# Transformer decoder layer with self-attention, cross-attention and a routed feed-forward block

A Trainium2 kernel in raw Bass, and a series of changes to it. Each change is traced through the code, then its result is given.

The kernel runs one decoder layer over eight batches of 128 tokens, with each engine following its own instruction stream inside one `nc.Block()`. A prologue transposes and splits the weights into high and low parts, a batch loop does the self-attention and builds cross-attention keys and values, a second phase does the cross-attention in groups of heads, and a last loop over pairs of batches does the feed-forward part. The Tensor engine writes eight PSUM banks, the Scalar engine takes the high part of a result, the Vector engine subtracts to get the low part, and `split3` multiplies with the two parts. GpSimd normalises probabilities, builds block-diagonal keys and computes reciprocal standard deviations. SBUF regions and PSUM banks are reused by hand, and only the named semaphores, the engines' own order and `dve.drain()` order the accesses.

## The inputs

The reference program's inputs, by name, type and shape:

~~~text
x: float32 [8, 128, 512]
ctx_4096: float32 [8, 128, 512]
L0_attn_Wq: float32 [512, 512]
L0_attn_Wk: float32 [128, 512]
L0_attn_Wv: float32 [128, 512]
L0_attn_Wo: float32 [512, 512]
L0_xattn_Wq: float32 [512, 4096]
L0_xattn_Wk: float32 [512, 512]
L0_xattn_Wv: float32 [512, 512]
L0_xattn_Wo: float32 [4096, 512]
L0_ffn_gate_w: float32 [512, 8]
L0_ffn_up_w: float32 [512, 1024]
L0_ffn_down_w: float32 [1024, 512]
L0_ffn_fc1_w: float32 [512, 256]
L0_ffn_fc2_w: float32 [256, 512]
L0_ffn_expert_w: float32 [256, 256]
L0_ffn_ln_gamma: float32 [512]
L0_ffn_ln_beta: float32 [512]
~~~

## The kernel

This version passes the check below. Parts that the changes do not touch are left out, as marked.

~~~python
from contextlib import ExitStack
import numpy as np
import concourse.bass as bass
from concourse import mybir
F32 = mybir.dt.float32
F32R = mybir.dt.float32r
ALU = mybir.AluOpType
ACT = mybir.ActivationFunctionType
AX = mybir.AxisListType
P = 128
NB = 8
D = 512
KC = D // P
EPS = 1e-5
SH, SKV, SD = 32, 8, 16
SG = SH // SKV
S_SCALE = 1.0 / float(np.sqrt(SD))
MASKED = -float(2.0 ** 126)
XH, XKV, XD = 32, 4, 128
XG = XH // XKV
KEYS = 2 * P
X_SCALE = 1.0 / float(np.sqrt(XD))
DUOS = NB * XG // 2
PB = XG // 2
INT, LAT, NE = 1024, 256, 8
IC, LC = INT // P, LAT // P
KB = 1024
def decoder_layer(nc, x, ctx, s_wq, s_wk, s_wv, s_wo, x_wq, x_wk, x_wv, x_wo, gate_w, up_w, down_w,
                  fc1_w, fc2_w, expert_w, gamma, beta, rope, out):
    with ExitStack() as stack:
        def sem(name):
            return stack.enter_context(nc.semaphore(name))
# ... lines 33 to 38 left out
        def sb(name, region, kb, shape, dt=F32):
            return nc.alloc_sbuf_tensor_at(name, [P, *shape], dt, offset=at[region] + int(kb * KB))
        def f32(ap):
            return ap.bitcast(F32)
# ... lines 43 to 94 left out
        VBW = P + SD
# ... lines 96 to 118 left out
        KV = sb("KV", "KV", 0, [3, 1024], F32R)
# ... lines 120 to 136 left out
        F2l = sb("F2l", "Q", 20, [LC, D], F32R)
        HBl = sb("HBl", "Q", 24, [IC, KEYS], F32R)
        EXh = sb("EXh", "KV", 8, [LC, LAT], F32R)
        EXl = sb("EXl", "KV", 10, [LC, LAT], F32R)
        xn3 = sb("xn3", "F", 0, [2, D])
        GTh = sb("GTh", "F", 4, [KC, P], F32R)
        GTl = sb("GTl", "F", 6, [KC, P], F32R)
        gate_raw = sb("gate_raw", "F", 8.5, [KC, NE])
        X3h = sb("X3h", "KV", 0, [KC, KEYS], F32R)
        X3l = sb("X3l", "KV", 4, [KC, KEYS], F32R)
        gam = sb("gam", "WO", 0, [D])
        bet = sb("bet", "WO", 2, [D])
        ysh = sb("ysh", "WO", 12, [2, D])
        yy = sb("yy", "WO", 16, [2, D])
        yo = sb("yo", "WO", 20, [2, D])
        xb = sb("xb", "WO", 24, [2, D])
        lgT = sb("lgT", "WO", 28, [KEYS])
        logits = sb("logits", "WO", 29.25, [2, NE])
        hr = sb("hr", "O", 0, [2, D])
        hq = sb("hq", "O", 4, [2, D])
        LTh = sb("LTh", "O", 8, [LC, KEYS], F32R)
        LTl = sb("LTl", "O", 10, [LC, KEYS], F32R)
        ETh = sb("ETh", "O", 12, [LC, KEYS], F32R)
        ETl = sb("ETl", "O", 14, [LC, KEYS], F32R)
        kv_scratch = nc.dram_tensor("kv_scratch", (XKV, NB, P, 1024), F32, kind="Internal").ap()
        bank = [stack.enter_context(nc.psum_tensor(f"bank{i}", [P, 512], F32)) for i in range(8)]
        def split3(pe, dst, lh, ll, rh, rl, start, stop):
            pe.matmul(dst, lh, rh, start=start, stop=False)
            pe.matmul(dst, lh, rl, start=False, stop=False)
            return pe.matmul(dst, ll, rh, start=False, stop=stop)
        ld_x0, ld_x, ld_q, ld_kv, ld_o, ld_xk, ld_xv, ld_rope, ld_cx, st_kv, st_xt = (sem(n) for n in (
            "ld_x0", "ld_x", "ld_q", "ld_kv", "ld_o", "ld_xk", "ld_xv", "ld_rope", "ld_cx", "st_kv", "st_xt"))
        g_const, g_rstd1, g_rstd, g_kbd, g_norm, g_xw = (sem(n) for n in (
            "g_const", "g_rstd1", "g_rstd", "g_kbd", "g_norm", "g_xw"))
        pe_w, pe_xn, pe_ht, pe_qkv, pe_kvp, pe_qk, pe_s, pe_pt, pe_pv, pe_wo = (sem(n) for n in (
            "pe_w", "pe_xn", "pe_ht", "pe_qkv", "pe_kvp", "pe_qk", "pe_s", "pe_pt", "pe_pv", "pe_wo"))
        a_w, a_xn, a_ht, a_v, a_kvp, a_qk, a_exp, a_pt, a_o = (sem(n) for n in (
            "a_w", "a_xn", "a_ht", "a_v", "a_kvp", "a_qk", "a_exp", "a_pt", "a_o"))
        a_wog, a_xw, v_xw = sem("a_wog"), sem("a_xw"), sem("v_xw")
        v_c, v_w, v_st, v_xn, v_xnl, v_htl, v_rt, v_qr, v_vl, v_kvl, v_qkl, v_kbd, v_mx, v_nb, \
            v_rec, v_ptl, v_ol, v_x2, v_st2, v_xn2 = (sem(n) for n in (
                "v_c", "v_w", "v_st", "v_xn", "v_xnl", "v_htl", "v_rt", "v_qr", "v_vl", "v_kvl",
                "v_qkl", "v_kbd", "v_mx", "v_nb", "v_rec", "v_ptl", "v_ol", "v_x2", "v_st2", "v_xn2"))
        b_ld_first = sem("b_ld_first")
        b_ld = [sem(f"b_ld{i}") for i in range(4)]
        b_kv = [sem(f"b_kv{i}") for i in range(3)]
        b_pe_q, b_pe_s, b_pe_pt, b_pe_pv, b_pe_wo = (sem(n) for n in (
            "b_pe_q", "b_pe_s", "b_pe_pt", "b_pe_pv", "b_pe_wo"))
        b_a_w, b_a_q, b_a_exp, b_a_pt, b_a_o = (sem(n) for n in (
            "b_a_w", "b_a_q", "b_a_exp", "b_a_pt", "b_a_o"))
        b_v_mx, b_v_nb, b_v_rec, b_v_pt, b_v_q, b_v_o, b_v_x = (sem(n) for n in (
            "b_v_mx", "b_v_nb", "b_v_rec", "b_v_pt", "b_v_q", "b_v_o", "b_v_x"))
        b_g_w, b_g_norm = sem("b_g_w"), sem("b_g_norm")
        ld_gate, c_ld, c_out = sem("ld_gate"), sem("c_ld"), [sem("c_out0"), sem("c_out1")]
        c_pe_x, c_pe_g, c_pe_gt, c_pe_h, c_pe_l, c_pe_e, c_pe_y = (sem(n) for n in (
            "c_pe_x", "c_pe_g", "c_pe_gt", "c_pe_h", "c_pe_l", "c_pe_e", "c_pe_y"))
        c_a_x, c_a_g, c_a_hr, c_a_h, c_a_l, c_a_y = (sem(n) for n in (
            "c_a_x", "c_a_g", "c_a_hr", "c_a_h", "c_a_l", "c_a_y"))
        c_v_g0, c_v_st, c_v_xn, c_v_x, c_v_h2, c_v_h, c_v_l, c_v_r, c_v_y, c_v_n = (
            sem(n) for n in ("c_v_g0", "c_v_st", "c_v_xn", "c_v_x", "c_v_h2", "c_v_h", "c_v_l",
                             "c_v_r", "c_v_y", "c_v_n"))
        c_g_r, c_g_xb = sem("c_g_r"), sem("c_g_xb")
        W0 = XG
        WPG = 2 * XG
        ffn_chunks = (
            [(up_w[kc * P:(kc + 1) * P, n * D:(n + 1) * D], UPh[:, kc, n * D:(n + 1) * D],
              UPl[:, kc, n * D:(n + 1) * D]) for kc in range(KC) for n in range(INT // D)]
            + [(fc1_w[c * 2 * P:(c + 1) * 2 * P, :].rearrange("(k p) n -> p k n", p=P),
                F1h[:, 2 * c:2 * c + 2, :], F1l[:, 2 * c:2 * c + 2, :]) for c in range(KC // 2)]
            + [(fc2_w[c * P:(c + 1) * P, :], F2h[:, c, :], F2l[:, c, :]) for c in range(LC)]
            + [(down_w[c * P:(c + 1) * P, :], DNh[:, c, :], DNl[:, c, :]) for c in range(IC)]
            + [(expert_w.rearrange("(k p) n -> p k n", p=P), EXh[:, :, :], EXl[:, :, :])])
        NUP = KC * INT // D
        NFC = KC // 2 + LC
        NF = len(ffn_chunks)
        def wq_src(g, h):
            return x_wq.rearrange("(k p) (h n) -> h p k n", p=P, n=XD)[XG * g + h]
        def wo_src(g, h):
            return x_wo.rearrange("(h p) n -> h p n", p=XD)[XG * g + h]
# ... lines 216 to 235 left out
        WBANK = (2, 3, 4, 5, 6, 7, 4, 5, 6, 7)
        QBANK = (2, 3, 5, 4)
        LN3_STEPS = (22, 24)
        VBANK = (4, 1)
        block = stack.enter_context(nc.Block())
        @block.sync
        def _(sp):
            sp.dma_start(x_res[:, 0, :], x[0]).then_inc(ld_x0, 16)
            sp.dma_start(rope_t[:], rope).then_inc(ld_rope, 16)
            sp.dma_start(rawQ[:], s_wq.rearrange("(m p) n -> p m n", p=P)).then_inc(ld_q, 16)
            sp.dma_start(rawKV[:, 0, :], s_wk).then_inc(ld_kv, 16)
            sp.dma_start(rawKV[:, 1, :], s_wv).then_inc(ld_kv, 16)
            sp.dma_start(rawO[:], s_wo.rearrange("(m p) n -> p m n", p=P)).then_inc(ld_o, 16)
            sp.dma_start(rawXK[:], x_wk.rearrange("(k p) n -> p k n", p=P)).then_inc(ld_xk, 16)
            sp.dma_start(rawXV[:], x_wv.rearrange("(k p) n -> p k n", p=P)).then_inc(ld_xv, 16)
            sp.dma_start(x_res[:, 1:, :], x[1:].rearrange("b t d -> t b d")).then_inc(ld_x, 16)
            sp.dma_start(cx[:], ctx[0]).then_inc(ld_cx, 16)
# ... lines 253 to 259 left out
            def store_kv(b):
                sp.wait_ge(v_kvl, 4 * b + 8)
                sp.dma_start(kv_scratch[:, b].rearrange("g p n -> p g n"), f32(KVst[:])).then_inc(st_kv, 16)
# ... lines 263 to 323 left out
        def _(gp):
# ... lines 325 to 345 left out
            def diagonal_keys(b, ms):
                for m in ms:
                    gp.wait_ge(a_qk, 2 * b + 2)
                    src = f32(KTh[:, m, :]).unsqueeze(1).to_broadcast([P, SG, P])
                    gp.tensor_tensor(Kbdh[:, m, :].rearrange("p (c k) -> p c k", c=SG), src,
                                     bd_mask[:].unsqueeze(2).to_broadcast([P, SG, P]), ALU.mult).then_inc(g_kbd, 1)
            def lo_part(src, count, dst, hi):
                gp.wait_ge(b_a_w, count)
                gp.tensor_tensor(dst, src, f32(hi), ALU.subtract).then_inc(b_g_w, 1)
            def first_wq_lo(h):
                lo_part(raw_first[:, h, :].rearrange("p (k n) -> p k n", k=KC), h + 1, WQl[:, h, :, :], WQh[:, h, :, :])
            def batch(b, last):
                for j in range(SKV):
                    if j == 2 and not last:
                        inv_std1(b + 1)
                    gp.wait_ge(v_rec, SKV * b + j + 1)
                    pj = Pa[:, j % 3, :].rearrange("p (c k) -> p c k", c=SG)
                    gp.tensor_tensor(pj, pj, a_rec[:, SG * j:SG * j + SG].unsqueeze(2).to_broadcast([P, SG, P]),
                                     ALU.mult).then_inc(g_norm, 1)
                if not last:
                    diagonal_keys(b + 1, (0, 1))
                else:
                    first_wq_lo(0)
                    first_wq_lo(1)
                gp.wait_ge(v_st2, b + 1)
                gp.tensor_tensor(rstd[:], var_eps[:], half[:], ALU.pow).then_inc(g_rstd, 1)
                if not last:
                    diagonal_keys(b + 1, (2, 3))
            gp.wait_ge(g_const, 6 + 2 * SD)
            diagonal_keys(0, range(KC))
            gp.wait_ge(a_xw, 1)
            gp.tensor_tensor(XKl[:], rawXK[:], f32(XKh[:]), ALU.subtract).then_inc(g_xw, 1)
            with gp.Fori(0, NB - 1) as b:
                batch(b, False)
            batch(NB - 1, True)
            def norm(g, k):
                gp.wait_ge(b_v_rec, DUOS * g + k + 1)
                pk = Pb[:, k % 4, :, :]
                gp.tensor_tensor(pk, pk, b_rec[:, k % 4, :].unsqueeze(2).to_broadcast([P, 2, KEYS]),
                                 ALU.mult).then_inc(b_g_norm, 1)
            def inv_std(n):
                gp.wait_ge(c_v_st, n)
                gp.tensor_tensor(rstd[:], var_eps[:], half[:], ALU.pow).then_inc(c_g_r, 1)
            for h in range(2, XG):
# ... lines 390 to 408 left out
            def pair(c, last):
                for t in range(2):
                    gp.wait_ge(c_ld, 32)
                    gp.wait_ge(c_v_n, 6 * c + 6)
                    gp.tensor_tensor(xb[:, t, :], x_res[:, 2 * c + t, :], bet[:], ALU.add).then_inc(c_g_xb, 1)
                for t in range(2 if last else 4):
                    inv_std(4 * c + t + 3)
# ... lines 416 to 419 left out
        def _(pe):
            def turn_weights(n):
                for m in range(KC):
                    if n < 4:
                        src = rawQ[:, m, n * P:(n + 1) * P]
                    elif n < 6:
                        kc = 2 * (n - 4) + m // 2
                        src = rawKV[:, m % 2, kc * P:(kc + 1) * P]
                    else:
                        src = rawOg[:, m, (n - 6) * P:(n - 5) * P]
                    op = pe.transpose(bank[WBANK[n]][:, m * P:(m + 1) * P], src, ident[:])
                op.then_inc(pe_w, 1)
            def turn_xn(b):
                pe.wait_ge(v_xn, b + 1)
                for kc in range(KC):
                    op = pe.transpose(bank[0][:, kc * P:(kc + 1) * P], xn[:, kc * P:(kc + 1) * P], ident[:])
                op.then_inc(pe_xn, 1)
            def q_product(kcs):
                for kc in kcs:
                    op = split3(pe, bank[1][:], xnTh[:, kc, :], xnTl[:, kc, :], SQh[:, kc, :], SQl[:, kc, :],
                                kc == 0, kc == KC - 1)
                if KC - 1 in kcs:
                    op.then_inc(pe_qkv, 1)
            def kv_product(kcs):
                for kc in kcs:
                    op = split3(pe, bank[0][:, 0:2 * P], xnTh[:, kc, :], xnTl[:, kc, :], SKVh[:, kc, :],
                                SKVl[:, kc, :], kc == 0, kc == KC - 1)
                if KC - 1 in kcs:
                    op.then_inc(pe_qkv, 1)
# ... lines 449 to 461 left out
            def cross_values(t, kcs):
                for kc in kcs:
                    op = split3(pe, bank[VBANK[t]][:], HTh[:, kc, t * P:(t + 1) * P], HTl[:, kc, t * P:(t + 1) * P],
                                XVh[:, kc, :], XVl[:, kc, :], kc == 0, kc == KC - 1)
                if KC - 1 in kcs:
                    op.then_inc(pe_kvp, 1)
            def cross_keys(n):
# ... lines 469 to 474 left out
                op.then_inc(pe_kvp, 1)
            def scores(b, j):
                bk = bank[2 + j % 3]
                m, r = j // 2, 64 * (j % 2)
                if j >= 3:
                    pe.wait_ge(a_exp, SKV * b + j - 2)
                elif j < 2:
                    pe.wait_ge(v_qkl, 2 * b + 2)
                pe.wait_ge(g_kbd, KC * b + m + 1)
                pe.wait_ge(v_kbd, KC * b + m + 1)
                pe.matmul(bk[:].rearrange("p (c k) -> p c k", c=SG), ident_r[:],
                          mask_r[:].unsqueeze(1).to_broadcast([P, SG, P]), start=True, stop=False)
                rows = slice(r, r + 64)
                split3(pe, bk[:], QTh[rows, m, :], QTl[rows, m, :], Kbdh[rows, m, :], Kbdl[rows, m, :],
                       False, True).then_inc(pe_s, 1)
# ... lines 490 to 497 left out
            def batch(b, last):
# ... lines 499 to 515 left out
                    if j == SKV - 1:
                        op.then_inc(pe_pv, 1)
                for j in range(SKV):
                    turn(j)
                    if j + 3 < SKV:
                        scores(b, j + 3)
                    if j == 5 and not last:
                        kv_product((0, 1))
                    if j == 6 and not last:
                        kv_product((2, 3))
                    if j == 7:
                        pe.wait_ge(v_htl, 2 * b + 1)
                        pe.wait_ge(v_xw, 1)
                        pe.wait_ge(g_xw, 1)
                        cross_values(0, (0,))
                    if j == 1:
                        pe.wait_ge(v_kvl, 4 * b + 4)
                        turn_context(b)
                    if j >= 1:
                        values(j - 1)
                    if j == 1 and not last:
                        turn_xn(b + 1)
                    if j == 3 and not last:
                        pe.wait_ge(v_xnl, b + 2)
                        pe.wait_ge(v_htl, 2 * b + 1)
                        q_product((0, 1))
# ... lines 542 to 568 left out
                    queries(4, 3, 0, QBANK[1])
                else:
                    scores(b + 1, 2)
                pe.wait_ge(v_htl, 2 * b + 2)
                cross_keys(0)
                cross_keys(1)
                cross_values(1, range(KC))
            pe.wait_ge(g_const, 6)
            pe.wait_ge(ld_q, 16)
            for n in range(4):
                turn_weights(n)
            turn_xn(0)
            pe.wait_ge(v_w, 4)
            pe.wait_ge(v_xnl, 1)
            q_product(range(KC))
            pe.wait_ge(ld_kv, 32)
            for n in range(4, 6):
                turn_weights(n)
            pe.wait_ge(v_w, 6)
            kv_product(range(KC))
            pe.wait_ge(a_wog, KC)
            for n in range(6, 10):
                turn_weights(n)
            turn_qk(0, q_first)
            pe.wait_ge(v_c, 4)
            scores(0, 0)
            scores(0, 1)
            pe.wait_ge(v_w, 10)
            scores(0, 2)
            with pe.Fori(0, NB - 1) as b:
                batch(b, False)
            batch(NB - 1, True)
            def scores_b(g, k):
                b, i = k // PB, k % PB
                slot = b % 3
                if i == 0:
                    pe.wait_ge(b_kv[slot], 16 * ((3 if slot < 2 else 2) * g + b // 3 + 1))
                if b % 2 == 0:
                    pe.wait_ge(b_v_q, 4 + 16 * g + 4 * (b // 2) - 4 + i + 1)
                for h in range(2):
                    head = 2 * i + h
# ... lines 610 to 686 left out
            def pair(c, last):
                pe.wait_ge(c_v_x, 2 * c + 2)
                pe.wait_ge(c_v_y, 2 * c + 1)
                for kc in range(KC):
                    op = split3(pe, bank[0][:, 0:KEYS], GTh[:, kc, :], GTl[:, kc, :], X3h[:, kc, :], X3l[:, kc, :],
                                kc == 0, kc == KC - 1)
                op.then_inc(c_pe_g, 1)
                pe.wait_ge(c_v_y, 2 * c + 2)
                for m in range(LC):
                    for kc in range(KC):
                        op = split3(pe, bank[1][:, m * KEYS:(m + 1) * KEYS], F1h[:, kc, m * P:(m + 1) * P],
                                    F1l[:, kc, m * P:(m + 1) * P], X3h[:, kc, :], X3l[:, kc, :], kc == 0, kc == KC - 1)
                op.then_inc(c_pe_l, 1)
                for n in range(IC // 2):
                    for mm in range(2):
                        m = 2 * n + mm
                        for kc in range(KC):
                            op = split3(pe, bank[2 + n][:, mm * KEYS:(mm + 1) * KEYS], UPh[:, kc, m * P:(m + 1) * P],
                                        UPl[:, kc, m * P:(m + 1) * P], X3h[:, kc, :], X3l[:, kc, :],
                                        kc == 0, kc == KC - 1)
                    op.then_inc(c_pe_h, 1)
                    if n == 0:
                        pe.wait_ge(c_a_g, c + 2)
                        for t in range(2):
                            op = pe.transpose(bank[0][:, KEYS + t * P:KEYS + (t + 1) * P],
                                              lgT[:, t * P:(t + 1) * P], ident[:])
                        op.then_inc(c_pe_gt, 1)
                    if n == 1:
                        pe.wait_ge(b_g_w, W0 + WPG * (XKV - 1) + XG + NF)
                        pe.wait_ge(c_v_l, 2 * c + 1)
                        for m in range(LC):
                            for kc in range(LC):
                                op = split3(pe, bank[1][:, m * KEYS:(m + 1) * KEYS], EXh[:, kc, m * P:(m + 1) * P],
                                            EXl[:, kc, m * P:(m + 1) * P], LTh[:, kc, :], LTl[:, kc, :],
                                            kc == 0, kc == LC - 1)
                        op.then_inc(c_pe_e, 1)
                pe.wait_ge(c_v_l, 2 * c + 2)
                pe.wait_ge(c_v_r, c + 1)
                for t in range(2):
                    for kc in range(LC):
                        op = split3(pe, bank[t][:], ETh[:, kc, t * P:(t + 1) * P], ETl[:, kc, t * P:(t + 1) * P],
                                    F2h[:, kc, :], F2l[:, kc, :], kc == 0, kc == LC - 1)
                    op.then_inc(c_pe_y, 1)
                if not last:
                    pe.wait_ge(c_v_h, 4 * c + 2)
                    turn_x3(c + 1)
                pe.wait_ge(b_v_x, NB * XKV + 1)
                for t in range(2):
                    for m in range(IC):
                        if t == 0 and m % 2 == 0:
                            pe.wait_ge(c_v_h, 4 * c + m // 2 + 1)
                        op = split3(pe, bank[6 + t][:], HBh[:, m, t * P:(t + 1) * P], HBl[:, m, t * P:(t + 1) * P],
                                    DNh[:, m, :], DNl[:, m, :], m == 0, m == IC - 1)
                    op.then_inc(c_pe_y, 1)
# ... lines 741 to 744 left out
        def _(act):
            def hi(dst, src):
                return act.activation(dst, src, ACT.Copy)
            def weight_a(n):
                act.wait_ge(pe_w, n + 1)
                if n < 4:
                    dst = SQh[:, n, :]
                elif n < 6:
                    dst = SKVh[:, 2 * (n - 4):2 * (n - 4) + 2, :].rearrange("p k n -> p (k n)")
                else:
                    dst = SOh[:, n - 6, :]
                hi(dst, bank[WBANK[n]][:]).then_inc(a_w, 1)
# ... lines 757 to 795 left out
            def batch(b, last):
                for j in range(SKV):
                    if 3 <= j + 2 < SKV:
                        probs(b, j + 2)
                    act.wait_ge(pe_pt, SKV * b + j + 1)
                    hi(PTah[:, j % 2, :], bank[5 + j % 2][:]).then_inc(a_pt, 1)
                    if j == 1:
                        context_hi(b)
                    if j == 2 and not last:
                        xn_hi(b + 1)
                act.wait_ge(pe_pv, b + 1)
                hi(OTh, bank[7][:]).then_inc(a_o, 1)
                if not last:
                    qk_hi(b + 1)
                    values_hi(b + 1)
                else:
                    for h in range(6):
                        first_wq(h)
                act.wait_ge(st_kv, 16 * b + 16)
                cross_values_hi(b, 0)
                latents_hi(b)
                if not last:
                    probs(b + 1, 0)
                    probs(b + 1, 1)
                cross_keys_hi(b, 0)
                if not last:
                    probs(b + 1, 2)
                cross_keys_hi(b, 1)
                cross_values_hi(b, 1)
# ... lines 825 to 830 left out
            for m in range(KC):
                act.activation(rawOg[:, m, :].rearrange("p (g j d) -> p g j d", g=SG, j=SKV),
                               rawO[:, m, :].rearrange("p (j g d) -> p g j d", j=SKV, g=SG),
                               ACT.Copy).then_inc(a_wog, 1)
            act.wait_ge(ld_xk, 16)
            hi(XKh[:], rawXK[:]).then_inc(a_xw, 1)
            qk_hi(0)
            for n in range(6, 10):
# ... lines 839 to 841 left out
            act.wait_ge(ld_xv, 16)
            hi(XVh[:], rawXV[:]).then_inc(a_xw, 1)
            for j in range(3):
                probs(0, j)
# ... lines 846 to 872 left out
            act.wait_ge(c_v_g0, 2)
            hi(GTh[:, :, 0:NE], gate_raw[:]).then_inc(c_a_g, 1)
            def outputs(g, k):
                act.wait_ge(b_pe_pv, DUOS * g + k + 1)
# ... lines 877 to 909 left out
            def x3_hi(c):
                for t in range(2):
                    act.wait_ge(c_pe_x, 2 * c + t + 1)
                    hi(X3h[:, :, t * P:(t + 1) * P],
                       bank[2 + t][:].rearrange("p (k n) -> p k n", k=KC)).then_inc(c_a_x, 1)
            def pair(c, last):
                act.wait_ge(c_pe_g, c + 1)
                hi(lgT[:], bank[0][:, 0:KEYS]).then_inc(c_a_g, 1)
                act.wait_ge(c_pe_l, c + 1)
                hi(LTh[:].rearrange("p m n -> p (m n)"), bank[1][:]).then_inc(c_a_l, 1)
                for n in range(IC // 2):
                    act.wait_ge(c_pe_h, 4 * c + n + 1)
                    act.activation(hr[:, n % 2, :], bank[2 + n][:], ACT.Relu).then_inc(c_a_hr, 1)
                    if n == 2:
                        act.wait_ge(c_pe_e, c + 1)
                        hi(ETh[:].rearrange("p m n -> p (m n)"), bank[1][:]).then_inc(c_a_l, 1)
                    act.wait_ge(c_v_h2, 4 * c + n + 1)
                    hi(HBh[:, 2 * n:2 * n + 2, :].rearrange("p m n -> p (m n)"), hq[:, n % 2, :]).then_inc(c_a_h, 1)
                if not last:
                    x3_hi(c + 1)
                for t in range(2):
                    act.wait_ge(c_pe_y, 4 * c + 3 + t)
                    hi(ysh[:, t, :], bank[6 + t][:]).then_inc(c_a_y, 1)
            x3_hi(0)
            with act.Fori(0, NB // 2 - 1) as c:
                pair(c, False)
            pair(NB // 2 - 1, True)
        @block.vector
        def _(dve):
            def lo(dst, src, hi_part):
                return dve.tensor_tensor(dst, src, f32(hi_part), ALU.subtract)
            dve.memset(f32(Vbdh[:]), 0.0).then_inc(v_c, 1)
            dve.memset(f32(Vbdl[:]), 0.0).then_inc(v_c, 1)
            dve.wait_ge(g_const, 6)
            dve.tensor_copy(ident_r[:], ident[:]).then_inc(v_c, 1)
            dve.tensor_copy(mask_r[:], mask_f[:]).then_inc(v_c, 1)
            def ln1_stats(b):
                dve.drain()
                dve.bn_stats(stats1[:], x_res[:, b, :])
                dve.drain()
                dve.bn_aggr(mv1[:], stats1[:])
                dve.drain()
                dve.tensor_scalar(var1[:], mv1[:, 1:2], EPS, None, ALU.add).then_inc(v_st, 1)
            def weight_a(n):
                dve.wait_ge(a_w, n + 1)
                if n < 4:
                    dst, h = SQl[:, n, :], SQh[:, n, :]
                elif n < 6:
                    dst = SKVl[:, 2 * (n - 4):2 * (n - 4) + 2, :].rearrange("p k n -> p (k n)")
                    h = SKVh[:, 2 * (n - 4):2 * (n - 4) + 2, :].rearrange("p k n -> p (k n)")
                else:
                    dst, h = SOl[:, n - 6, :], SOh[:, n - 6, :]
                lo(dst, bank[WBANK[n]][:], h).then_inc(v_w, 1)
            def norm_stats(src, sem_st):
                dve.drain()
                dve.bn_stats(stats[:], src)
                dve.drain()
                dve.bn_aggr(mv[:], stats[:])
                dve.drain()
                dve.tensor_scalar(var_eps[:], mv[:, 1:2], EPS, None, ALU.add).then_inc(sem_st, 1)
            cosf, sinf = rope_t[:, 0:SD], rope_t[:, SD:2 * SD]
            HD = SD // 2
            def ln1(b):
                dve.wait_ge(g_rstd1, b + 1)
                dve.tensor_scalar(xn[:], x_res[:, b, :], mv1[:, 0:1], rstd1[:], ALU.subtract,
                                  ALU.mult).then_inc(v_xn, 1)
            def ln1_lo(b):
                dve.wait_ge(a_xn, b + 1)
                lo(xnTl[:], bank[0][:].rearrange("p (k n) -> p k n", k=KC), xnTh[:]).then_inc(v_xnl, 1)
            def rotate(src, t1, t2, m, nh):
                s4, a4, b4 = (t.rearrange("p (m h d) -> p m h d", m=m, d=SD) if len(t.shape) == 2 else
                              t.rearrange("p m (h d) -> p m h d", d=SD) for t in (src, t1, t2))
                cos4 = cosf.unsqueeze(1).unsqueeze(1).to_broadcast([P, m, nh, SD])
                sin4 = [sinf[:, n * HD:(n + 1) * HD].unsqueeze(1).unsqueeze(1).to_broadcast([P, m, nh, HD])
                        for n in range(2)]
                dve.tensor_tensor(a4, s4, cos4, ALU.mult).then_inc(v_rt, 1)
                dve.tensor_tensor(b4[:, :, :, 0:HD], s4[:, :, :, HD:SD], sin4[0], ALU.mult).then_inc(v_rt, 1)
                dve.tensor_tensor(b4[:, :, :, HD:SD], s4[:, :, :, 0:HD], sin4[1], ALU.mult).then_inc(v_rt, 1)
            def rope_q(b, t1, t2, q):
                dve.wait_ge(pe_qkv, 2 * b + 1)
                rotate(bank[1][:], t1, t2, KC, SH // KC)
                dve.wait_ge(v_rt, 6 * b + 3)
                dve.tensor_tensor(q, t1, t2, ALU.add).then_inc(v_qr, 1)
            def rope_k(b, t1, t2):
                dve.wait_ge(pe_qkv, 2 * b + 2)
# ... lines 995 to 998 left out
                dve.tensor_tensor(kr[:].rearrange("p (j g d) -> p j g d", j=SKV, g=SG), k1, k2,
                                  ALU.add).then_inc(v_qr, 1)
            def values_lo(b):
                dve.wait_ge(a_v, b + 1)
                vv = [t[:].rearrange("p (j c) -> p j c", c=VBW)[:, :, 0:SD] for t in (Vbdl, Vbdh)]
                lo(vv[0], bank[0][:, P:2 * P].rearrange("p (j d) -> p j d", j=SKV), vv[1]).then_inc(v_vl, 1)
            def qk_lo(b):
                dve.wait_ge(a_qk, 2 * b + 1)
                lo(QTl[:], bank[2][:].rearrange("p (k n) -> p k n", k=KC), QTh[:]).then_inc(v_qkl, 1)
                dve.wait_ge(a_qk, 2 * b + 2)
                lo(KTl[:], bank[3][:].rearrange("p (k n) -> p k n", k=KC), KTh[:]).then_inc(v_qkl, 1)
            def diagonal_keys(b, ms):
                dve.wait_ge(v_qkl, 2 * b + 2)
                for m in ms:
                    dve.tensor_tensor(Kbdl[:, m, :].rearrange("p (c k) -> p c k", c=SG),
                                      f32(KTl[:, m, :]).unsqueeze(1).to_broadcast([P, SG, P]),
                                      bd_mask[:].unsqueeze(2).to_broadcast([P, SG, P]), ALU.mult).then_inc(v_kbd, 1)
            def latents(b, t):
                dve.wait_ge(a_ht, 2 * b + t + 1)
                src = bank[1 - t][:].rearrange("p (k n) -> p k n", k=KC)
                cols = slice(t * P, (t + 1) * P)
                lo(HTl[:, :, cols], src, HTh[:, :, cols]).then_inc(v_htl, 1)
            def cross_values_lo(b, t):
                dve.wait_ge(a_kvp, 4 * b + 3 * t + 1)
# ... lines 1023 to 1025 left out
            def cross_keys_lo(b, n):
                dve.wait_ge(a_kvp, 4 * b + n + 2)
                lo(KVst[:, 2 * n:2 * n + 2, KEYS:2 * KEYS], bank[6 + n][:].rearrange("p (g n) -> p g n", g=2),
                   KVst[:, 2 * n:2 * n + 2, 0:KEYS]).then_inc(v_kvl, 1)
            def maxima(b, j):
                dve.wait_ge(pe_s, SKV * b + j + 1)
                hs = slice(SG * j, SG * j + SG)
                dve.tensor_reduce(a_max[:, hs], bank[2 + j % 3][:].rearrange("p (c k) -> p c k", c=SG), AX.X,
                                  ALU.max).then_inc(v_mx, 1)
                dve.wait_ge(v_mx, SKV * b + j + 1)
                dve.tensor_scalar(a_nb[:, hs], a_max[:, hs], -S_SCALE, None, ALU.mult).then_inc(v_nb, 1)
            def reciprocals_a(b, j):
                dve.wait_ge(a_exp, SKV * b + j + 1)
                hs = slice(SG * j, SG * j + SG)
                dve.reciprocal(a_rec[:, hs], a_sum[:, hs]).then_inc(v_rec, 1)
            def batch(b, last, stats_ahead):
                for j in range(SKV):
                    if j + 3 < SKV:
                        maxima(b, j + 3)
                    dve.wait_ge(a_pt, SKV * b + j + 1)
                    lo(PTal[:, j % 2, :], bank[5 + j % 2][:], PTah[:, j % 2, :]).then_inc(v_ptl, 1)
                    if j == 0 and not last:
                        ln1(b + 1)
                    if 3 <= j + 2 < SKV:
                        reciprocals_a(b, j + 2)
                    if j == 1:
                        latents(b, 0)
                    if last:
                        continue
                    if j == 2:
                        ln1_lo(b + 1)
                    if j == 5:
                        rope_q(b + 1, rope_q1, rope_q2, q_rot)
                    if j == 6:
                        rope_k(b + 1, rope_k1, rope_k2)
                dve.wait_ge(a_o, b + 1)
                lo(OTl, bank[7][:], OTh).then_inc(v_ol, 1)
                if not last:
                    qk_lo(b + 1)
                    diagonal_keys(b + 1, (0, 1))
                    values_lo(b + 1)
                dve.wait_ge(pe_wo, b + 1)
                dve.tensor_tensor(x_res[:, b, :], x_res[:, b, :], bank[7][:], ALU.add).then_inc(v_x2, 1)
                norm_stats(x_res[:, b, :], v_st2)
                dve.wait_ge(g_rstd, b + 1)
                dve.tensor_scalar(xn2[:], x_res[:, b, :], mv[:, 0:1], rstd[:], ALU.subtract,
                                  ALU.mult).then_inc(v_xn2, 1)
                cross_values_lo(b, 0)
                latents(b, 1)
                if not last:
                    maxima(b + 1, 0)
                    maxima(b + 1, 1)
                    maxima(b + 1, 2)
                    diagonal_keys(b + 1, (2, 3))
                    reciprocals_a(b + 1, 0)
                    reciprocals_a(b + 1, 1)
                cross_keys_lo(b, 0)
                if stats_ahead:
                    ln1_stats(b + 2)
                cross_keys_lo(b, 1)
                if not last:
                    reciprocals_a(b + 1, 2)
                cross_values_lo(b, 1)
            dve.wait_ge(ld_x0, 16)
            ln1_stats(0)
            ln1(0)
            for n in range(4):
                weight_a(n)
            ln1_lo(0)
            for n in range(4, 6):
                weight_a(n)
            dve.wait_ge(ld_rope, 16)
            rope_q(0, Pa[:, 0, :], Pa[:, 1, :], q_first[:].rearrange("p m n -> p (m n)"))
            rope_k(0, Pa[:, 2, 0:P], Pa[:, 2, P:2 * P])
            qk_lo(0)
            dve.wait_ge(g_const, 6 + 2 * SD)
            diagonal_keys(0, (0, 1))
            for n in range(6, 10):
                weight_a(n)
            values_lo(0)
            for j in range(3):
                maxima(0, j)
            diagonal_keys(0, (2, 3))
            dve.wait_ge(ld_x, 16)
            ln1_stats(1)
            for j in range(3):
                reciprocals_a(0, j)
            dve.wait_ge(a_xw, 2)
            lo(XVl[:], rawXV[:], XVh[:]).then_inc(v_xw, 1)
            dve.sem_inc(v_kvl, 4)
            with dve.Fori(0, NB - 2) as b:
                batch(b, False, True)
            batch(NB - 2, False, False)
            batch(NB - 1, True, False)
            def maxima_b(g, k):
                dve.wait_ge(b_pe_s, DUOS * g + k + 1)
                dve.tensor_reduce(b_max[:, k % 4, :], bank[k % 3][:].rearrange("p (h k) -> p h k", h=2), AX.X,
                                  ALU.max).then_inc(b_v_mx, 1)
                dve.wait_ge(b_v_mx, DUOS * g + k + 1)
                dve.tensor_scalar(b_nb[:, k % 4, :], b_max[:, k % 4, :], -X_SCALE, None, ALU.mult).then_inc(b_v_nb, 1)
            def reciprocals(g, k):
                dve.wait_ge(b_a_exp, DUOS * g + k + 1)
# ... lines 1128 to 1132 left out
            def residual(g, b):
                dve.wait_ge(b_pe_wo, PB * NB * g + PB * b + PB + 1)
                dve.tensor_tensor(x_res[:, b, :], x_res[:, b, :], bank[7][:], ALU.add).then_inc(b_v_x, 1)
            dve.memset(f32(GTh[:]), 0.0).then_inc(c_v_g0, 1)
            dve.memset(f32(GTl[:]), 0.0).then_inc(c_v_g0, 1)
# ... lines 1138 to 1141 left out
            def ln3(c, t, n):
                dve.wait_ge(c_g_r, n)
                dve.tensor_scalar(xn3[:, t, :], x_res[:, 2 * c + t, :], mv[:, 0:1], rstd[:], ALU.subtract,
                                  ALU.mult).then_inc(c_v_xn, 1)
            def x3_lo(c):
                for t in range(2):
                    dve.wait_ge(c_a_x, 2 * c + t + 1)
                    lo(X3l[:, :, t * P:(t + 1) * P], bank[2 + t][:].rearrange("p (k n) -> p k n", k=KC),
                       X3h[:, :, t * P:(t + 1) * P]).then_inc(c_v_x, 1)
# ... lines 1151 to 1154 left out
            for k in range(2):
                reciprocals(0, k)
            dve.wait_ge(c_a_g, 1)
            lo(GTl[:, :, 0:NE], gate_raw[:], GTh[:, :, 0:NE]).then_inc(c_v_g0, 1)
            def outputs(g, k):
                dve.wait_ge(b_a_o, DUOS * g + k + 1)
# ... lines 1161 to 1163 left out
            def group(g, last):
                for k in range(DUOS):
# ... lines 1166 to 1169 left out
                    dve.wait_ge(b_a_pt, DUOS * g + k + 1)
                    lo(PTl[:, k % 2, :], bank[3 + k % 2][:], PTh[:, k % 2, :]).then_inc(b_v_pt, 1)
                    if ahead:
                        reciprocals(gg, kk)
# ... lines 1174 to 1191 left out
            def pair(c, last):
                dve.wait_ge(c_a_l, 2 * c + 1)
                lo(LTl[:].rearrange("p m n -> p (m n)"), bank[1][:],
                   LTh[:].rearrange("p m n -> p (m n)")).then_inc(c_v_l, 1)
                for n in range(IC // 2):
                    dve.wait_ge(c_a_hr, 4 * c + n + 1)
                    dve.scalar_tensor_tensor(out=hq[:, n % 2, :], in0=bank[2 + n][:], scalar=0.0, in1=hr[:, n % 2, :],
                                             op0=ALU.max, op1=ALU.mult).then_inc(c_v_h2, 1)
                    if n == 2:
                        dve.wait_ge(c_a_l, 2 * c + 2)
                        lo(ETl[:].rearrange("p m n -> p (m n)"), bank[1][:],
                           ETh[:].rearrange("p m n -> p (m n)")).then_inc(c_v_l, 1)
                    dve.wait_ge(c_a_h, 4 * c + n + 1)
                    lo(HBl[:, 2 * n:2 * n + 2, :].rearrange("p m n -> p (m n)"), hq[:, n % 2, :],
                       HBh[:, 2 * n:2 * n + 2, :].rearrange("p m n -> p (m n)")).then_inc(c_v_h, 1)
                    if n == 1:
                        dve.wait_ge(c_pe_gt, c + 1)
                        dve.tensor_copy(logits[:], bank[0][:, KEYS:2 * KEYS].rearrange(
                            "p (t n) -> p t n", t=2)[:, :, 0:NE])
                        dve.drain()
                        for t in range(2):
                            dve.max(top8[:, t, :], logits[:, t, :])
                        dve.drain()
                        dve.tensor_tensor(route[:], top8[:, :, 0], top8[:, :, 1], ALU.add).then_inc(c_v_r, 1)
                    if not last and n in (0, 2):
                        norm_stats(x_res[:, 2 * c + 2 + n // 2, :], c_v_st)
                        ln3(c + 1, n // 2, 4 * c + 3 + n // 2)
                if not last:
                    x3_lo(c + 1)
                for t in range(2):
                    dve.wait_ge(c_a_y, 2 * c + t + 1)
                    dve.wait_ge(c_v_r, c + 1)
                    dve.scalar_tensor_tensor(out=yy[:, t, :], in0=bank[t][:], scalar=route[:, t:t + 1],
                                             in1=ysh[:, t, :], op0=ALU.mult, op1=ALU.add).then_inc(c_v_y, 1)
                    norm_stats(yy[:, t, :], c_v_st)
                    dve.wait_ge(c_g_r, 4 * c + t + (3 if last else 5))
                    dve.scalar_tensor_tensor(out=yy[:, t, :], in0=yy[:, t, :], scalar=mv[:, 0:1], in1=gam[:],
                                             op0=ALU.subtract, op1=ALU.mult).then_inc(c_v_n, 1)
                    dve.wait_ge(c_v_n, 6 * c + 3 * t + 7)
                    dve.wait_ge(c_g_xb, 2 * c + t + 1)
                    dve.wait_ge(c_out[t], 16 * c + 16)
                    dve.scalar_tensor_tensor(out=yo[:, t, :], in0=yy[:, t, :], scalar=rstd[:], in1=xb[:, t, :],
                                             op0=ALU.mult, op1=ALU.add).then_inc(c_v_n, 2)
            dve.sem_inc(c_v_y, 2)
            dve.sem_inc(c_v_n, 6)
            with dve.Fori(0, NB // 2 - 1) as c:
# ... lines 1238 to 1252 left out
_INS = ["x", "ctx_4096", "L0_attn_Wq", "L0_attn_Wk", "L0_attn_Wv", "L0_attn_Wo", "L0_xattn_Wq", "L0_xattn_Wk",
        "L0_xattn_Wv", "L0_xattn_Wo", "L0_ffn_gate_w", "L0_ffn_up_w", "L0_ffn_down_w", "L0_ffn_fc1_w",
        "L0_ffn_fc2_w", "L0_ffn_expert_w", "L0_ffn_ln_gamma", "L0_ffn_ln_beta"]
def kernel(**inputs):
# ... lines 1257 to 1262 left out
    for name in _INS:
        a = _np.ascontiguousarray(inputs[name])
        arrays[f"in_{name}_dram"] = a
        args.append(nc.dram_tensor(f"in_{name}_dram", a.shape, _mybir.dt.from_np(a.dtype), kind="ExternalInput").ap())
    table = rope_tables()
    arrays["rope_dram"] = table
    args.append(nc.dram_tensor("rope_dram", table.shape, _mybir.dt.from_np(table.dtype), kind="ExternalInput").ap())
    args.append(nc.dram_tensor("out_0_dram", (NB, P, D), F32, kind="ExternalOutput").ap())
# ... lines 1271 to 1274 left out
~~~

## The check

Each version is built for the chip and then run in the instruction-level simulator with its race detector on. The run must end, and the outputs must be finite and agree with the reference within bounds. A version can fail by a data race (a PSUM bank conflict among them), a semaphore race, a deadlock, NaN or inf, wrong values, a read of memory that it has not written, or a refusal by the build. The simulator fills memory that was never written with NaN and refuses most reads of bytes that still belong to an earlier tile.

## Change 1, to the kernel above

~~~diff
--- before.py
+++ after.py
@@ -146,7 +146,7 @@
         X3l = sb("X3l", "KV", 4, [KC, KEYS], F32R)
         gam = sb("gam", "WO", 0, [D])
         bet = sb("bet", "WO", 2, [D])
-        ysh = sb("ysh", "WO", 12, [2, D])
+        yr = sb("yr", "WO", 12, [2, D])
         yy = sb("yy", "WO", 16, [2, D])
         yo = sb("yo", "WO", 20, [2, D])
         xb = sb("xb", "WO", 24, [2, D])
@@ -927,9 +927,6 @@
                     hi(HBh[:, 2 * n:2 * n + 2, :].rearrange("p m n -> p (m n)"), hq[:, n % 2, :]).then_inc(c_a_h, 1)
                 if not last:
                     x3_hi(c + 1)
-                for t in range(2):
-                    act.wait_ge(c_pe_y, 4 * c + 3 + t)
-                    hi(ysh[:, t, :], bank[6 + t][:]).then_inc(c_a_y, 1)
             x3_hi(0)
             with act.Fori(0, NB // 2 - 1) as c:
                 pair(c, False)
@@ -1216,13 +1213,15 @@
                     if not last and n in (0, 2):
                         norm_stats(x_res[:, 2 * c + 2 + n // 2, :], c_v_st)
                         ln3(c + 1, n // 2, 4 * c + 3 + n // 2)
+                for t in range(2):
+                    dve.wait_ge(c_pe_y, 4 * c + 1 + t)
+                    dve.tensor_scalar(yr[:, t, :], bank[t][:], route[:, t:t + 1], None, ALU.mult).then_inc(c_v_y, 1)
                 if not last:
                     x3_lo(c + 1)
                 for t in range(2):
-                    dve.wait_ge(c_a_y, 2 * c + t + 1)
-                    dve.wait_ge(c_v_r, c + 1)
-                    dve.scalar_tensor_tensor(out=yy[:, t, :], in0=bank[t][:], scalar=route[:, t:t + 1],
-                                             in1=ysh[:, t, :], op0=ALU.mult, op1=ALU.add).then_inc(c_v_y, 1)
+                    dve.wait_ge(c_pe_y, 4 * c + 3 + t)
+                    dve.wait_ge(c_v_y, 2 * c + 3 + t)
+                    dve.tensor_tensor(yy[:, t, :], yr[:, t, :], bank[6 + t][:], ALU.add)
                     norm_stats(yy[:, t, :], c_v_st)
                     dve.wait_ge(c_g_r, 4 * c + t + (3 if last else 5))
                     dve.scalar_tensor_tensor(out=yy[:, t, :], in0=yy[:, t, :], scalar=mv[:, 0:1], in1=gam[:],
~~~

The change drops the Scalar-engine copy into `ysh`; the Vector engine now scales `bank[t]` by `route` into `yr` before `x3_lo`, then adds `bank[6 + t]`. Two things are to be checked: whether `c_v_y` releases `bank[0]` and `bank[1]` to the next `pair` only after their reads, and whether each read of `route`, `yr` and `yy` is ordered behind its write without the removed `c_v_r` wait.

`c_v_y` starts at 2 from `dve.sem_inc(c_v_y, 2)`. In pair `c` the two `tensor_scalar` instructions, which read `bank[0]` and `bank[1]`, raise it to 2c + 3 and 2c + 4. The Tensor engine's pair c + 1 waits for exactly 2c + 3 before the gate product writes `bank[0]` and for 2c + 4 before the `F1h` product writes `bank[1]`. `bank[6 + t]` is now read by `tensor_tensor`, which the drain in `norm_stats` follows; the next down product waits for `c_v_h` 4c + 5, raised later by the same Vector engine.

`route` is written with the increment of `c_v_r`. The Tensor engine waits for `c_v_r` c + 1 before the `F2h` product, whose increments bring `c_pe_y` to 4c + 1 and 4c + 2, and the Vector engine awaits those before it reads `route`. `yr` is read behind 2c + 3 + t, the count of its own write. The sum written to `yy` carries no increment, but `bn_stats` reads it behind `dve.drain()`.

The `F2h` product needs `c_v_l` 2c + 2 and `c_v_r` c + 1, both raised before the new waits, so no circle forms.

Verdict: it passes the check.

Result: the version passed the check.

## Change 2, on top of change 1

~~~diff
--- before.py
+++ after.py
@@ -172,7 +172,7 @@
             "pe_w", "pe_xn", "pe_ht", "pe_qkv", "pe_kvp", "pe_qk", "pe_s", "pe_pt", "pe_pv", "pe_wo"))
         a_w, a_xn, a_ht, a_v, a_kvp, a_qk, a_exp, a_pt, a_o = (sem(n) for n in (
             "a_w", "a_xn", "a_ht", "a_v", "a_kvp", "a_qk", "a_exp", "a_pt", "a_o"))
-        a_wog, a_xw, v_xw = sem("a_wog"), sem("a_xw"), sem("v_xw")
+        a_wog, a_xw = sem("a_wog"), sem("a_xw")
         v_c, v_w, v_st, v_xn, v_xnl, v_htl, v_rt, v_qr, v_vl, v_kvl, v_qkl, v_kbd, v_mx, v_nb, \
             v_rec, v_ptl, v_ol, v_x2, v_st2, v_xn2 = (sem(n) for n in (
                 "v_c", "v_w", "v_st", "v_xn", "v_xnl", "v_htl", "v_rt", "v_qr", "v_vl", "v_kvl",
@@ -190,8 +190,8 @@
         ld_gate, c_ld, c_out = sem("ld_gate"), sem("c_ld"), [sem("c_out0"), sem("c_out1")]
         c_pe_x, c_pe_g, c_pe_gt, c_pe_h, c_pe_l, c_pe_e, c_pe_y = (sem(n) for n in (
             "c_pe_x", "c_pe_g", "c_pe_gt", "c_pe_h", "c_pe_l", "c_pe_e", "c_pe_y"))
-        c_a_x, c_a_g, c_a_hr, c_a_h, c_a_l, c_a_y = (sem(n) for n in (
-            "c_a_x", "c_a_g", "c_a_hr", "c_a_h", "c_a_l", "c_a_y"))
+        c_a_x, c_a_g, c_a_hr, c_a_h, c_a_l = (sem(n) for n in (
+            "c_a_x", "c_a_g", "c_a_hr", "c_a_h", "c_a_l"))
         c_v_g0, c_v_st, c_v_xn, c_v_x, c_v_h2, c_v_h, c_v_l, c_v_r, c_v_y, c_v_n = (
             sem(n) for n in ("c_v_g0", "c_v_st", "c_v_xn", "c_v_x", "c_v_h2", "c_v_h", "c_v_l",
                              "c_v_r", "c_v_y", "c_v_n"))
@@ -371,10 +371,12 @@
                 gp.tensor_tensor(rstd[:], var_eps[:], half[:], ALU.pow).then_inc(g_rstd, 1)
                 if not last:
                     diagonal_keys(b + 1, (2, 3))
+            gp.wait_ge(a_xw, 1)
+            gp.tensor_tensor(XKl[:], rawXK[:], f32(XKh[:]), ALU.subtract).then_inc(g_xw, 1)
             gp.wait_ge(g_const, 6 + 2 * SD)
             diagonal_keys(0, range(KC))
-            gp.wait_ge(a_xw, 1)
-            gp.tensor_tensor(XKl[:], rawXK[:], f32(XKh[:]), ALU.subtract).then_inc(g_xw, 1)
+            gp.wait_ge(a_xw, 2)
+            gp.tensor_tensor(XVl[:], rawXV[:], f32(XVh[:]), ALU.subtract).then_inc(g_xw, 1)
             with gp.Fori(0, NB - 1) as b:
                 batch(b, False)
             batch(NB - 1, True)
@@ -525,8 +527,7 @@
                         kv_product((2, 3))
                     if j == 7:
                         pe.wait_ge(v_htl, 2 * b + 1)
-                        pe.wait_ge(v_xw, 1)
-                        pe.wait_ge(g_xw, 1)
+                        pe.wait_ge(g_xw, 2)
                         cross_values(0, (0,))
                     if j == 1:
                         pe.wait_ge(v_kvl, 4 * b + 4)
@@ -593,8 +594,9 @@
             pe.wait_ge(v_c, 4)
             scores(0, 0)
             scores(0, 1)
+            pe.wait_ge(v_w, 7)
+            scores(0, 2)
             pe.wait_ge(v_w, 10)
-            scores(0, 2)
             with pe.Fori(0, NB - 1) as b:
                 batch(b, False)
             batch(NB - 1, True)
@@ -1097,18 +1099,19 @@
             qk_lo(0)
             dve.wait_ge(g_const, 6 + 2 * SD)
             diagonal_keys(0, (0, 1))
-            for n in range(6, 10):
-                weight_a(n)
+            weight_a(6)
+            maxima(0, 0)
+            weight_a(7)
+            maxima(0, 1)
+            weight_a(8)
+            maxima(0, 2)
+            weight_a(9)
             values_lo(0)
             for j in range(3):
-                maxima(0, j)
+                reciprocals_a(0, j)
             diagonal_keys(0, (2, 3))
             dve.wait_ge(ld_x, 16)
             ln1_stats(1)
-            for j in range(3):
-                reciprocals_a(0, j)
-            dve.wait_ge(a_xw, 2)
-            lo(XVl[:], rawXV[:], XVh[:]).then_inc(v_xw, 1)
             dve.sem_inc(v_kvl, 4)
             with dve.Fori(0, NB - 2) as b:
                 batch(b, False, True)
~~~

The change moves the `XVl` subtraction to GpSimd, puts `XKl` ahead of `diagonal_keys`, interleaves `weight_a` with `maxima`, and issues `scores(0, 2)` at `v_w` 7. Two things are to be checked: whether the waits among `v_w`, `pe_s`, `a_exp` and `a_xw` can all be met in the new engine orders, and whether `g_xw` at 2 covers both `XKl` and `XVl` before `cross_values` reads.

On the Scalar engine `hi(XKh[:], rawXK[:])` stands before `qk_hi(0)`, and GpSimd's `diagonal_keys` awaits `a_qk` 2 anyway, so the moved wait for `a_xw` 1 adds no condition. The wait for 2 stands behind all four `g_kbd` increments, and `XVh` is copied before any `probs`.

On the Vector engine `weight_a(6)` brings `v_w` to 7. `scores(0, 0)` and `scores(0, 1)` need no `v_w` beyond 6, so `maxima(0, 0)` and `maxima(0, 1)` get `pe_s` 1 and 2. `scores(0, 2)` needs 7 and gives 3 for `maxima(0, 2)`; `weight_a(9)` then gives 10. The three `v_nb` counts precede the waits for `a_exp` 1 to 3. At 7 `bank[4]` is free, because `weight_a(6)` itself awaits `a_w` 7.

`g_xw` has two increments, one on `XKl` and one on `XVl`, so a count of 2 requires both. The `XVl` subtraction awaits `a_xw` 2, which covers `XVh`. The Tensor engine awaits 2 before `cross_values(0, (0,))`, and its `cross_keys` calls stand after that loop.

Verdict: it passes the check.

Result: the version passed the check.

## Change 3, on top of change 2

~~~diff
--- before.py
+++ after.py
@@ -579,12 +579,12 @@
             for n in range(4):
                 turn_weights(n)
             turn_xn(0)
+            pe.wait_ge(ld_kv, 32)
+            for n in range(4, 6):
+                turn_weights(n)
             pe.wait_ge(v_w, 4)
             pe.wait_ge(v_xnl, 1)
             q_product(range(KC))
-            pe.wait_ge(ld_kv, 32)
-            for n in range(4, 6):
-                turn_weights(n)
             pe.wait_ge(v_w, 6)
             kv_product(range(KC))
             pe.wait_ge(a_wog, KC)
@@ -594,9 +594,8 @@
             pe.wait_ge(v_c, 4)
             scores(0, 0)
             scores(0, 1)
-            pe.wait_ge(v_w, 7)
+            pe.wait_ge(v_w, 10)
             scores(0, 2)
-            pe.wait_ge(v_w, 10)
             with pe.Fori(0, NB - 1) as b:
                 batch(b, False)
             batch(NB - 1, True)
~~~

The change issues `turn_weights` for 4 and 5 before `q_product` and makes `scores(0, 2)` wait for `v_w` 10 instead of 7. Two things are to be checked: whether `bank[6]` and `bank[7]` are free when the earlier transposes write them, and whether `v_w` can reach 10 before `scores(0, 2)` gives the `pe_s` count that `maxima(0, 2)` awaits.

`WBANK` gives `bank[6]` and `bank[7]` to weights 4 and 5. Before them the Tensor engine writes only banks 2 to 5 in `turn_weights(0)` to `turn_weights(3)` and `bank[0]` in `turn_xn(0)`, so both banks are free. Their next writers, weights 8 and 9, stand behind the wait for `v_w` 6. The wait for `ld_kv` 32 depends on two loads alone. The first place holds.

`v_w` counts `weight_a` calls on the Vector engine. Its order there is `weight_a(6)`, `maxima(0, 0)`, `weight_a(7)`, `maxima(0, 1)`, `weight_a(8)`, `maxima(0, 2)`, `weight_a(9)`. `scores(0, 0)` and `scores(0, 1)` give `pe_s` 2, which lets the Vector engine reach `maxima(0, 2)` with `v_w` at 9.

`maxima(0, 2)` waits for `pe_s` 3, which only `scores(0, 2)` gives. That call now stands behind `pe.wait_ge(v_w, 10)`, and the tenth increment belongs to `weight_a(9)`, queued behind `maxima(0, 2)`. Each engine waits for the other. The third `v_nb` never comes either, so `probs(0, 2)` holds the Scalar engine too.

Verdict: it deadlocks.

Result: the version deadlocked.

~~~text
DeadlockException: Deadlock detected!
simulate(): machine quiescent with 23 timeline(s) still parked — deadlock:
  core 0 I-1329: parked on SemWait { wait: SyncWait { sync_type: semaphore, id: 139, ant_name: Some("v_w"), wait_mode: sem_ge_imm, wait_value: Some(10), wait_reg: None }, receive_overhead_ns: 12 }
  core 0 I-5393: parked on DeviceAcquire { device: Engine { engine: Activation, component: WAIT_STAGE }, role: OTHER, parts: DeviceParts { mask: 65535, mode: 0 } }
  core 0 I-5393: parked on SemWait { wait: SyncWait { sync_type: semaphore, id: 151, ant_name: Some("v_nb"), wait_mode: sem_ge_imm, wait_value: Some(3), wait_reg: None }, receive_overhead_ns: 8 }
  core 0 I-5394: parked on DeviceAcquire { device: Engine { engine: Activation, component: WAIT_STAGE }, role: OTHER, parts: DeviceParts { mask: 65535, mode: 0 } }
[cut]
~~~

## Change 4, on top of change 2

~~~diff
--- before.py
+++ after.py
@@ -172,7 +172,7 @@
             "pe_w", "pe_xn", "pe_ht", "pe_qkv", "pe_kvp", "pe_qk", "pe_s", "pe_pt", "pe_pv", "pe_wo"))
         a_w, a_xn, a_ht, a_v, a_kvp, a_qk, a_exp, a_pt, a_o = (sem(n) for n in (
             "a_w", "a_xn", "a_ht", "a_v", "a_kvp", "a_qk", "a_exp", "a_pt", "a_o"))
-        a_wog, a_xw = sem("a_wog"), sem("a_xw")
+        a_wog, a_xw, v_xw = sem("a_wog"), sem("a_xw"), sem("v_xw")
         v_c, v_w, v_st, v_xn, v_xnl, v_htl, v_rt, v_qr, v_vl, v_kvl, v_qkl, v_kbd, v_mx, v_nb, \
             v_rec, v_ptl, v_ol, v_x2, v_st2, v_xn2 = (sem(n) for n in (
                 "v_c", "v_w", "v_st", "v_xn", "v_xnl", "v_htl", "v_rt", "v_qr", "v_vl", "v_kvl",
@@ -371,12 +371,10 @@
                 gp.tensor_tensor(rstd[:], var_eps[:], half[:], ALU.pow).then_inc(g_rstd, 1)
                 if not last:
                     diagonal_keys(b + 1, (2, 3))
+            gp.wait_ge(g_const, 6 + 2 * SD)
+            diagonal_keys(0, range(KC))
             gp.wait_ge(a_xw, 1)
             gp.tensor_tensor(XKl[:], rawXK[:], f32(XKh[:]), ALU.subtract).then_inc(g_xw, 1)
-            gp.wait_ge(g_const, 6 + 2 * SD)
-            diagonal_keys(0, range(KC))
-            gp.wait_ge(a_xw, 2)
-            gp.tensor_tensor(XVl[:], rawXV[:], f32(XVh[:]), ALU.subtract).then_inc(g_xw, 1)
             with gp.Fori(0, NB - 1) as b:
                 batch(b, False)
             batch(NB - 1, True)
@@ -527,7 +525,8 @@
                         kv_product((2, 3))
                     if j == 7:
                         pe.wait_ge(v_htl, 2 * b + 1)
-                        pe.wait_ge(g_xw, 2)
+                        pe.wait_ge(v_xw, 1)
+                        pe.wait_ge(g_xw, 1)
                         cross_values(0, (0,))
                     if j == 1:
                         pe.wait_ge(v_kvl, 4 * b + 4)
@@ -579,12 +578,12 @@
             for n in range(4):
                 turn_weights(n)
             turn_xn(0)
+            pe.wait_ge(ld_kv, 32)
+            for n in range(4, 6):
+                turn_weights(n)
             pe.wait_ge(v_w, 4)
             pe.wait_ge(v_xnl, 1)
             q_product(range(KC))
-            pe.wait_ge(ld_kv, 32)
-            for n in range(4, 6):
-                turn_weights(n)
             pe.wait_ge(v_w, 6)
             kv_product(range(KC))
             pe.wait_ge(a_wog, KC)
@@ -1112,6 +1111,8 @@
             diagonal_keys(0, (2, 3))
             dve.wait_ge(ld_x, 16)
             ln1_stats(1)
+            dve.wait_ge(a_xw, 2)
+            lo(XVl[:], rawXV[:], XVh[:]).then_inc(v_xw, 1)
             dve.sem_inc(v_kvl, 4)
             with dve.Fori(0, NB - 2) as b:
                 batch(b, False, True)
~~~

The change returns the `XVl` subtraction to the Vector engine under `v_xw`, restores the earlier GpSimd order, and issues `turn_weights` for 4 and 5 before `q_product`. Two things are to be checked: whether `v_xw` and `g_xw` together cover `XVl` and `XKl` before their first matmul reads, and whether every `pe_w` and `v_w` wait can be met with `maxima` still interleaved among the `weight_a` calls.

`XVl` is written once, with the only increment of `v_xw`, behind the Vector engine's wait for `a_xw` 2. `XKl` is written once, with the only increment of `g_xw`, behind GpSimd's wait for `a_xw` 1. The Tensor engine awaits both counts at 1 before `cross_values(0, (0,))`; its `cross_keys` calls come after that loop. The wait for `a_xw` 2 cannot block: `XVh` is copied before `probs(0, 0)`, and `reciprocals_a(0, 2)` has already awaited `a_exp` 3.

`turn_weights(n)` runs once for each `n` from 0 to 9 in order, so `pe_w` n + 1 still stands for weight `n`. Weights 4 and 5 go to `bank[6]` and `bank[7]`, which nothing has used before. The Vector engine gives `v_w` 4, then `v_xnl` 1, then `v_w` 6, the order in which the Tensor engine awaits them.

`weight_a(6)` gives `v_w` 7 after `a_w` 7. `scores(0, 0)` and `scores(0, 1)` serve the first two `maxima`; `scores(0, 2)` needs no `v_w` beyond 7 and gives `pe_s` 3. `weight_a(9)` follows and gives 10 before `batch`.

Verdict: it passes the check.

Result: the version passed the check.

## Change 5, to the kernel above

~~~diff
--- before.py
+++ after.py
@@ -578,6 +578,9 @@
             for n in range(4):
                 turn_weights(n)
             turn_xn(0)
+            pe.wait_ge(ld_kv, 32)
+            for n in range(4, 6):
+                turn_weights(n)
             pe.wait_ge(v_w, 4)
             pe.wait_ge(v_xnl, 1)
             q_product(range(KC))
~~~

The change adds a `ld_kv` wait and `turn_weights` calls for 4 and 5 before `q_product`, keeping the same calls after it. Two things are to be checked: whether each `pe_w` count that `weight_a` awaits still stands for the transposes of its own `n`, and whether every write of `bank[6]` and `bank[7]` by `turn_weights` is ordered against the reads in `weight_a`.

`turn_weights(n)` raises `pe_w` by one per call. The calls 0 to 3 give 1 to 4, the new calls give 5 and 6, and the kept calls for 4 and 5 give 7 and 8. `weight_a(4)` and `weight_a(5)` therefore start on the new calls. From `n` = 6 the counts are off by two: the 7 that `weight_a(6)` awaits now stands for the second transposes of weight 4. That count no longer holds the Scalar engine back for weight 6, but it reaches weight 6 only after `qk_hi(0)`, whose input `turn_qk(0, q_first)` transposes behind `turn_weights(6)` to `turn_weights(9)`.

The second `turn_weights(4)` writes `bank[6]` earlier, right after `q_product`. `weight_a(4)` on the Scalar engine reads that bank from `pe_w` 5 on. Between, the Tensor engine awaits `v_w` 4 and `v_xnl` 1, which cover weights 0 to 3 and the copy of `xnTh`, and `ld_kv` 32, already met. None covers the read for weight 4; `pe.wait_ge(v_w, 6)` comes later.

The rewritten values are the same, but the Trainium skill's page "PSUM — Partial Sum Buffer" says that two engines in one bank and quadrant collide, reads included. The write of `bank[6]` races with the Scalar engine's read.

Verdict: it fails with a data race.

Result: the version failed with a data race.

~~~text
PsumBankConflict: PSUM bank conflict (core 0): PE WRITE(bank6) and the earlier Activation READ(bank6) both use PSUM bank 6, partitions 0-31, and nothing orders them: the earlier instruction is Activation instruction #6 and engine PE is only synchronized with Activation instructions through #5. Two engines may not access one 2048-byte PSUM bank within the same 32-partition quadrant at the same time, reads included and whether or not their bytes overlap (here partitions 0-127 on Activation and 0-127 on PE): the bank is one single-ported RAM per partition and the hardware does not arbitrate. On trn2 the NEFF runs to completion and NRT reports TRAINIUM_NC_ERROR_TYPE_PSUM_COLLISION (NRT_EXEC_COMPLETED_WITH_ERR, code 1004), a colliding read can return corrupted data and a colliding Activation or DVE write is mostly dropped; measured for every pairing of a PE write, an Activation read or write and a DVE read or write in one block, clean across quadrants and across banks. Order the two with a semaphore wait, or put them on different banks. (neuron-cc's scheduler fences such pairs, in a pass concourse does not run; Tile serializes the accesses to each PSUM bank.)
[cut]
~~~

## Change 6, on top of change 1

~~~diff
--- before.py
+++ after.py
@@ -578,12 +578,12 @@
             for n in range(4):
                 turn_weights(n)
             turn_xn(0)
+            pe.wait_ge(ld_kv, 32)
+            for n in range(4, 6):
+                turn_weights(n)
             pe.wait_ge(v_w, 4)
             pe.wait_ge(v_xnl, 1)
             q_product(range(KC))
-            pe.wait_ge(ld_kv, 32)
-            for n in range(4, 6):
-                turn_weights(n)
             pe.wait_ge(v_w, 6)
             kv_product(range(KC))
             pe.wait_ge(a_wog, KC)
@@ -593,8 +593,9 @@
             pe.wait_ge(v_c, 4)
             scores(0, 0)
             scores(0, 1)
+            pe.wait_ge(v_w, 7)
+            scores(0, 2)
             pe.wait_ge(v_w, 10)
-            scores(0, 2)
             with pe.Fori(0, NB - 1) as b:
                 batch(b, False)
             batch(NB - 1, True)
@@ -1097,16 +1098,19 @@
             qk_lo(0)
             dve.wait_ge(g_const, 6 + 2 * SD)
             diagonal_keys(0, (0, 1))
-            for n in range(6, 10):
-                weight_a(n)
+            weight_a(6)
+            maxima(0, 0)
+            weight_a(7)
+            maxima(0, 1)
+            weight_a(8)
+            maxima(0, 2)
+            weight_a(9)
             values_lo(0)
             for j in range(3):
-                maxima(0, j)
+                reciprocals_a(0, j)
             diagonal_keys(0, (2, 3))
             dve.wait_ge(ld_x, 16)
             ln1_stats(1)
-            for j in range(3):
-                reciprocals_a(0, j)
             dve.wait_ge(a_xw, 2)
             lo(XVl[:], rawXV[:], XVh[:]).then_inc(v_xw, 1)
             dve.sem_inc(v_kvl, 4)
~~~

The change issues `turn_weights` for 4 and 5 before `q_product`, interleaves `weight_a` with `maxima`, brings `reciprocals_a` forward, and lets `scores(0, 2)` start at `v_w` 7. Two things are to be checked: whether `bank[4]` has been read for weight 6 by both engines when `scores(0, 2)` writes it, and whether the `pe_s`, `v_w` and `a_exp` waits can all be met in the new order.

`WBANK[6]` is 4, and `scores(0, 2)` writes `bank[2 + 2]`, the same bank. The seventh increment of `v_w` sits on the subtraction in `weight_a(6)`, which reads `bank[4]`. That call first awaits `a_w` 7, the Scalar engine's copy of the same bank. At 7 both reads are finished. Weights 7 to 9 lie in banks 5 to 7, and the wait for 10 still precedes `batch`.

The early calls for weights 4 and 5 write `bank[6]` and `bank[7]`, which no earlier Tensor instruction uses, and `pe_w` keeps its order.

After `weight_a(6)` the Vector engine awaits `pe_s` 1 and 2 in the first two `maxima`. `scores(0, 0)` and `scores(0, 1)` need `v_qkl` 2 and `v_kbd` 1, both raised before `weight_a(6)`. `maxima(0, 2)` awaits `pe_s` 3, and `scores(0, 2)` needs `v_w` 7 and `v_kbd` 2, also raised, and `g_kbd` 2, which GpSimd gives on `g_const` and `a_qk` 2, both already awaited by the Vector engine. `weight_a(9)` then gives 10. The three `v_nb` counts are out before `reciprocals_a` awaits `a_exp` 1 to 3, and those scores use `m` 0 and 1, so the later `diagonal_keys(0, (2, 3))` is not needed for them.

Verdict: it passes the check.

Result: the version passed the check.

## Change 7, to the kernel above

~~~diff
--- before.py
+++ after.py
@@ -1108,8 +1108,6 @@
             diagonal_keys(0, (2, 3))
             dve.wait_ge(ld_x, 16)
             ln1_stats(1)
-            for j in range(3):
-                reciprocals_a(0, j)
             dve.wait_ge(a_xw, 2)
             lo(XVl[:], rawXV[:], XVh[:]).then_inc(v_xw, 1)
             dve.sem_inc(v_kvl, 4)
~~~

The change deletes the three `reciprocals_a(0, j)` calls that the Vector engine makes after `ln1_stats(1)` and before the batch loop. Two things are to be checked: whether `v_rec` still reaches every count for which the GpSimd `batch` waits, and whether the `a_rec` columns for `j` of 0 to 2 in batch 0 are written before GpSimd multiplies `Pa` by them.

`v_rec` is raised in `reciprocals_a`, once per call. Each of the eight Vector `batch` calls makes five, for `j + 2` of 3 to 7, and each of the seven that are not last adds three for `b + 1`: 40 + 21 = 61. GpSimd's `batch` awaits `SKV * b + j + 1`, up to 64, so the count falls three short.

It already fails at the first wait, for 1. The first call left is `reciprocals_a(0, 3)` at `j` = 1, behind `maxima(0, 3)` at `j` = 0, which awaits `pe_s` 4. The prologue gave 3; the fourth comes from `scores(0, 3)`, which the Tensor engine issues after `turn(0)`. `turn(0)` transposes the probabilities that GpSimd normalises in place, so it needs `g_norm` 1. That increment sits on the multiply behind `v_rec` 1. GpSimd waits for Vector, Vector for Tensor, and Tensor for GpSimd.

Columns 0 to 11 of `a_rec` also lack their batch 0 write. The multiply that would read them stands behind the unmet wait, so the deadlock comes first.

Verdict: it deadlocks.

Result: the version deadlocked.

~~~text
DeadlockException: Deadlock detected!
simulate(): machine quiescent with 9 timeline(s) still parked — deadlock:
  Core 0: DVE waits for PE, PE waits for PL, PL waits for DVE.
  The program has branches, so an instruction said to be still to come may never run.
  Core 0: DVE is stuck at I-6626 (TensorReduce, kernel.py:1033): pe_s (Sem123) is 3 and must be >= 4. PE I-1359 (Matmult, kernel.py:166) would add 1, but comes 10 instructions after I-8156, where PE is stuck; 12 more instructions would add to it.
  Core 0: PE is stuck at I-8156 (FusedRegOps, just before kernel.py:506): g_norm (Sem115) is 0 and must be >= 1. PL I-744 (TensorTensor, kernel.py:363) would add 1, but PL is stuck at it; 15 more instructions would add to it.
[cut]
~~~

## Change 8, to the kernel above

~~~diff
--- before.py
+++ after.py
@@ -593,8 +593,9 @@
             pe.wait_ge(v_c, 4)
             scores(0, 0)
             scores(0, 1)
+            pe.wait_ge(v_w, 7)
+            scores(0, 2)
             pe.wait_ge(v_w, 10)
-            scores(0, 2)
             with pe.Fori(0, NB - 1) as b:
                 batch(b, False)
             batch(NB - 1, True)
~~~

The change lets the Tensor engine issue `scores(0, 2)` once `v_w` reaches 7 and moves the wait for 10 behind it, before the batch loop. Two things are to be checked: whether `v_w` at 7 means that both reads of weight 6 from `bank[4]` are finished, and whether the wait for 10 still precedes every later write to `bank[5]`, `bank[6]` and `bank[7]`.

`WBANK[6]` is 4, and `scores(0, 2)` writes `bank[2 + 2]`. On the Vector engine the calls `weight_a(0)` to `weight_a(6)` give the first seven increments of `v_w`; the Trainium skill's page "PSUM — Partial Sum Buffer" calls that engine's queue a strict FIFO. The seventh sits on the subtraction that reads `bank[4]`, and `weight_a(6)` first awaits `a_w` 7, the Scalar engine's copy of that bank. At 7 both reads are finished. The other operands of `scores(0, 2)` are covered as well: `v_c` 4 and `v_qkl` 2 have been awaited, and the call itself awaits `g_kbd` 2 and `v_kbd` 2.

Weights 7, 8 and 9 lie in banks 5, 6 and 7. Between the two waits the Tensor engine issues `scores(0, 2)` alone, which touches only `bank[4]`. The wait for 10 still stands before `batch`, and with it before every later write of those three banks.

The count of 10 is always reached: `weight_a(7)` to `weight_a(9)` follow directly, need `a_w` 8 to 10, and stand ahead of `maxima(0, 0)`, so they depend on no score.

Verdict: it passes the check.

Result: the version passed the check.
